# A change to a kernel

A Trainium2 kernel in Tile for eight cores. Each change is traced through the code before it is run; then its result is given, and at the end why.

## The inputs

From the reference program:

~~~python
kernel_name = 'mk_recurrent_d1_jaxref_r8_e57d2d'
~~~

The reference program's inputs, by name, type and shape, before any split over the cores:

~~~text
L0_attn_x: bfloat16 [1, 1024, 256]
L0_attn_Wq: bfloat16 [256, 256]
L0_attn_Wk: bfloat16 [256, 256]
L0_attn_Wv: bfloat16 [256, 256]
L0_attn_Wo: bfloat16 [256, 256]
L0_attn_lambda_q1: bfloat16 [16]
L0_attn_lambda_k1: bfloat16 [16]
L0_attn_lambda_q2: bfloat16 [16]
L0_attn_lambda_k2: bfloat16 [16]
L0_attn_g: bfloat16 [32]
L0_ffn_gate_w: bfloat16 [16, 256]
L0_ffn_expert_bias: bfloat16 [16]
L0_ffn_w1: bfloat16 [16, 256, 176]
L0_ffn_w2: bfloat16 [16, 176, 256]
L0_ffn_w3: bfloat16 [16, 256, 176]
L0_ffn_sw1: bfloat16 [256, 352]
L0_ffn_sw2: bfloat16 [352, 256]
L0_ffn_sw3: bfloat16 [256, 352]
~~~

## The kernel

This version passes the check below.

~~~python
import math
import concourse.bass as bass
from concourse import mybir
from concourse.libnrt import PhysicalAddress, logical_to_physical_core_id
from concourse.replica_groups import get_dma_mask_from_physical
F32 = mybir.dt.float32
BF = mybir.dt.bfloat16
ALU = mybir.AluOpType
ACTF = mybir.ActivationFunctionType
AX = mybir.AxisListType
ET = mybir.EngineType
LAMBDA_INIT = 0.8 - 0.6 * math.exp(-0.3 * 12)
EPS = 1e-5
NEG = -1.0e30
SAFE = 1e30
GROUPS = [list(range(8))]
SPIN = (15, 6, 6, 3)
SILU = (5, 6)
def input_shard_spec():
    return {"L0_attn_x": (None, ("core_a", "core_b", "hbm"), None)}
def route_to_first(arm, r):
    first = arm.logical - arm.logical % 8
    dst = logical_to_physical_core_id(first, arm.node_id_4)
    mask = get_dma_mask_from_physical(logical_to_physical_core_id(first + r, arm.node_id_4), dst)
    return PhysicalAddress.from_phys(dst, node_id=arm.node_id_4), mask, bin(mask).count("1")
def kernel(tc, ins, outs):
    nc = tc.nc
    out = outs[0]
    ins = {k: v[tuple(slice(None) for _ in v.shape)] for k, v in ins.items()}
    x = ins["L0_attn_x"]
    V, A, T, G, S = nc.vector, nc.scalar, nc.tensor, nc.gpsimd, nc.sync
    with (
        tc.sbuf_pool(name="sb", bufs=1) as sb,
        tc.psum_pool(name="ps", bufs=1) as ps,
        tc.manual_schedule(engines={ET.PE, ET.Activation, ET.DVE, ET.Pool, ET.SP}),
    ):
        def tile(shape, dt, name, **kw):
            return sb.tile(shape, dt, name=name, **kw)
        def sm(name, dt=F32, n=512):
            return ps.tile([128, n], dt, tag="sm", bufs=3, name=name)
        O2 = ps.tile([128, 512], F32, tag="O", bufs=1, name="O2")
        def after(inst, dep, why):
            tc.add_manual_dep(inst.ins, dep.ins.name,
                              mybir.DependencyInfo(mybir.DependencyClass.Sync, mybir.DependencyReason.DATA),
                              reason=why)
        xo = tile([128, 256], BF, "xo")
        wq = tile([128, 2, 256], BF, "wq")
        wk = tile([128, 2, 256], BF, "wk")
        wv = tile([128, 2, 256], BF, "wv")
        gw = tile([16, 256], BF, "gw")
        biasb = tile([128, 16], BF, "biasb")
        w1 = tile([128, 4, 1424], BF, "w1")
        w3 = tile([128, 4, 1424], BF, "w3")
        sw1 = tile([128, 704], BF, "sw1")
        sw3 = tile([128, 704], BF, "sw3")
        w2b = tile([128, 16, 256], BF, "w2b")
        w2s = tile([128, 8, 256], BF, "w2s")
        cwb = tile([128, 128], BF, "cwb")
        cwT = tile([16, 128], BF, "cwT")
        CW = [tile([128, 8, 128], BF, f"CW{i}") for i in range(2)]
        cwd = tc.dram_tile([16, 128], BF, name="cwd")
        sw2 = tile([128, 3, 256], BF, "sw2")
        wo = tile([128, 2, 256], BF, "wo")
        lamv = tile([128, 4, 16], BF, "lamv")
        gv = tile([32, 1], BF, "gv")
        spread = tile([32, 4, 32], BF, "spread")
        ident = tile([128, 128], BF, "ident")
        ones = tile([128, 128], BF, "ones")
        epsc = tile([128, 1], F32, "epsc")
        expo = tile([128, 8], F32, "expo")
        warm = tile([128, 512], BF, "warm")
        every = [tile([128, 4, 256], BF, f"every{i}") for i in range(2)]
        srcQ = [tile([128, 2, 128], BF, f"srcQ{i}") for i in range(2)]
        srcK = tile([128, 2, 128], BF, "srcK")
        srcV = tile([128, 8, 33], BF, "srcV")
        qa = tile([64, 8, 128], BF, "qa")
        ka = tile([64, 8, 128], BF, "ka")
        vA = tile([128, 8, 33], BF, "vA")
        os_ = tile([128, 8, 32], BF, "os_")
        orx = tile([128, 8, 32], BF, "orx")
        hT = tile([128, 27, 128], BF, "hT")
        def pk(name, e=None):
            s = ins[name] if e is None else ins[name][e]
            if e is None:
                return s.rearrange("(p k) c -> p k c", k=2)
            return s.rearrange("e (p k) c -> p e k c", k=2)
        def load4(g):
            e = slice(4 * g, 4 * g + 4)
            for t, n in ((w1, "L0_ffn_w1"), (w3, "L0_ffn_w3")):
                yield S.dma_start(out=t[:, g, 0:1408].rearrange("p (e k c) -> p e k c", e=4, k=2),
                                  in_=pk(n, e))
        L0, L1, L2, L3 = (load4(g) for g in range(4))
        S.dma_start(out=xo[:], in_=x[0])
        S.dma_start(out=wk[:], in_=pk("L0_attn_Wk"))
        S.dma_start(out=wq[:], in_=pk("L0_attn_Wq"))
        S.dma_start(out=wv[:], in_=pk("L0_attn_Wv"))
        next(L0)
        next(L0)
        S.dma_start(out=biasb[:], in_=ins["L0_ffn_expert_bias"].partition_broadcast(128))
        S.dma_start(out=gv[:], in_=ins["L0_attn_g"].unsqueeze(1))
        next(L1)
        V.memset(warm[:], 0.0)
        V.memset(epsc[:], EPS)
        V.memset(expo[:], -0.5)
        rl16 = tile([128, 4, 2, 2], F32, "rl16")
        okl = tile([128, 32], BF, "okl")
        flag = tile([1, 1], mybir.dt.int32, "flag")
        sqs = [tile([128, 2, 33], F32, f"sq{i}") for i in range(2)]
        for t in sqs:
            V.memset(t[:, :, 32:33], 32.0 * EPS)
        V.memset(ka[:], 1.0)
        V.memset(cwb[:], 0.0)
        V.memset(srcV[:], 1.0)
        for t in (w1, w3):
            V.memset(t[:, :, 1408:], 0.0)
        G.memset(ident[:], 0.0)
        G.affine_select(out=ident[:], in_=ident[:], compare_op=ALU.not_equal, fill=1.0,
                        base=0, pattern=[[-1, 128]], channel_multiplier=1)
        G.tensor_copy(spread[:], ident[0:32, 0:32].unsqueeze(1).to_broadcast([32, 4, 32]))
        G.memset(ones[:], 1.0)
        G.dma_start(out=gw[:], in_=ins["L0_ffn_gate_w"])
        pw = ps.tile([128, 1024], F32, tag="sp", bufs=2, name="pw")
        def spin(n):
            for _ in range(n):
                T.matmul(pw[:, 0:128], lhsT=warm[:, 0:128], rhs=warm[:, 0:128], start=True, stop=True)
        spin(SPIN[0])
        with tc.collective(replica_groups=GROUPS, shared_outs=[qa[:], ka[:], vA[:]], sems=3) as cc:
            st = tile([128, 6], F32, "st")
            mv = tile([128, 2], F32, "mv")
            rstd = tile([128, 1], F32, "rstd")
            xn = tile([128, 256], BF, "xn")
            xoT = tile([128, 2, 128], BF, "xoT")
            xrT = tile([128, 2, 128], BF, "xrT")
            gT = tile([128, 2, 16], BF, "gT")
            wqp = tile([128, 2, 2, 128], BF, "wqp")
            wkp = tile([128, 2, 2, 128], BF, "wkp")
            junk = tile([128, 1], F32, "junk")
            A.activation(junk[:], epsc[:], ACTF.Sqrt, bias=epsc[:])
            for k in range(2):
                G.tensor_copy(wkp[:, k].rearrange("p s (h d) -> p s h d", h=8),
                              wk[:, k].rearrange("p (h s d) -> p s h d", h=8, s=2))
            G.memset(w2s[:].rearrange("p a b -> p (a b)").bitcast(F32), 0.0)
            prt = sm("prt", BF, 1024)
            for k in range(2):
                T.transpose(prt[:, 128 * k : 128 * k + 128], xo[:, k::2], ident[:])
            spin(SPIN[1])
            V.bn_stats(out=st[:], in_=xo[:])
            V.bn_aggr(out=mv[:], in_=st[:])
            A.copy(xrT[:], prt[:, 0:256].rearrange("p (k t) -> p k t", k=2))
            A.activation(rstd[:], mv[:, 1:2], ACTF.Sqrt, bias=epsc[:])
            V.reciprocal(rstd[:], rstd[:])
            for k in range(2):
                A.copy(wqp[:, k].rearrange("p s (h d) -> p s h d", h=8),
                       wq[:, k].rearrange("p (h s d) -> p s h d", h=8, s=2))
            V.tensor_scalar(out=xn[:], in0=xo[:], scalar1=mv[:, 0:1], scalar2=rstd[:],
                            op0=ALU.subtract, op1=ALU.mult)
            A.activation(junk[:], epsc[:], ACTF.Exp)
            spin(SPIN[2])
            pt = sm("pt", BF, 1024)
            for k in range(2):
                T.transpose(pt[:, 128 * k : 128 * k + 128], xn[:, k::2], ident[:])
            pg = O2[:, 448:512].bitcast(BF)
            for k in range(2):
                T.transpose(pg[:, 16 * k : 16 * k + 16], gw[:, k::2], ident[0:16, 0:16])
            V.tensor_copy(xoT[:], pt[:, 0:256].rearrange("p (k t) -> p k t", k=2))
            V.tensor_copy(gT[:], pg[:, 0:32].rearrange("p (k e) -> p k e", k=2))
            spin(SPIN[3])
            pk_ = sm("pk_")
            pq_ = [ps.tile([128, 1024], F32, tag="sp", bufs=2, name="pq0"), sm("pq1")]
            for p, w in (((pk_, pk_), wkp), (pq_, wqp)):
                for i in range(2):
                    o0 = 128 * i if p[0] is p[1] else 0
                    for k in range(2):
                        T.matmul(p[i][:, o0 : o0 + 128], lhsT=w[:, k, i, :],
                                 rhs=xoT[:, k, :], start=(k == 0), stop=(k == 1))
            pv = ps.tile([128, 1024], F32, tag="sp", bufs=2, name="pv")
            for k in range(2):
                T.matmul(pv[:, 0:256], lhsT=xoT[:, k, :], rhs=wv[:, k, :], start=(k == 0), stop=(k == 1))
            for s in range(2):
                A.copy(srcK[:, s, :], pk_[:, 128 * s : 128 * s + 128])
            V.tensor_copy(srcQ[0][:, 0, :], pq_[0][:, 0:128])
            A.copy(srcQ[1][:, 0, :], pq_[1][:, 0:128])
            for s in range(2):
                ecp = V.scalar_tensor_tensor(out=srcQ[s][:, 1, :], in0=srcK[:, s, :], scalar=-1.0,
                                             in1=pq_[s][:, 0:128], op0=ALU.mult, op1=ALU.mult)
            A.copy(srcV[:, :, 0:32], pv[:, 0:256].rearrange("p (h d) -> p h d", h=8))
            pat = "R (S a) c t -> S (c a) R t"
            ik = 0
            for c in range(2):
                ik += cc.remote_dma_broadcast_einops(ka[32 * c : 32 * c + 16], srcK[:, c, :], remote_sem=cc.sems[0],
                                                     rearrange="R (S a) t -> S a R t")
            iq = 0
            for c in range(2):
                iq += cc.remote_dma_broadcast_einops(qa[32 * c : 32 * c + 32], srcQ[c][:],
                                                     remote_sem=cc.sems[1], rearrange=pat)
            iv = cc.remote_dma_broadcast_einops(vA[:], srcV[:], remote_sem=cc.sems[2], rearrange="R p S f -> S p R f")
            cc.wait_inc(cc.sems[0], ik, acquire=[ka[:]])
            cc.wait_inc(cc.sems[1], iq, acquire=[qa[:]])
            cc.wait_inc(cc.sems[2], iv, acquire=[vA[:]])
        after(next(L1), ecp, "weights behind the exchange")
        next(L2)
        for i, n in enumerate(("q1", "k1", "q2", "k2")):
            S.dma_start(out=lamv[:, i, :], in_=ins["L0_attn_lambda_" + n].partition_broadcast(128))
        next(L2)
        next(L3)
        pl = O2
        for k in range(2):
            T.matmul(pl[:, 0:16], lhsT=xrT[:, k, :], rhs=gT[:, k, :], start=(k == 0), stop=(k == 1))
        for k in range(2):
            T.matmul(pl[:, 16:32], lhsT=ones[:], rhs=gT[:, k, :], start=(k == 0), stop=(k == 1))
        lm = tile([128, 2, 16], F32, "lm")
        ls = tile([128, 2, 1], F32, "ls")
        nlam = tile([128, 1], F32, "nlam")
        gsc = tile([128, 1], F32, "gsc")
        wos = tile([128, 2, 256], BF, "wos")
        gsum = tile([128, 16], F32, "gsum")
        lg = tile([128, 16], F32, "lg")
        hr = tile([128, 1], F32, "hr")
        bias2 = tile([128, 16], F32, "bias2")
        th0 = tile([128, 16], F32, "th0")
        sc = tile([128, 16], F32, "sc")
        sel = tile([128, 16], F32, "sel")
        gs = tile([128, 8], F32, "gs")
        m8 = tile([128, 8], F32, "m8")
        gm = tile([128, 4], F32, "gm")
        mk = tile([128, 16], F32, "mk")
        m8b = tile([128, 8], F32, "m8b")
        cw = tile([128, 16], F32, "cw")
        cs_ = tile([128, 1], F32, "cs_")
        V.tensor_scalar(out=gsum[:], in0=pl[:, 16:32], scalar1=mv[:, 0:1], scalar2=None, op0=ALU.mult)
        V.tensor_scalar(out=hr[:], in0=rstd[:], scalar1=0.5, scalar2=None, op0=ALU.mult)
        V.tensor_tensor(out=lg[:], in0=pl[:, 0:16], in1=gsum[:], op=ALU.subtract)
        A.activation(th0[:], lg[:], ACTF.Tanh, scale=hr[:])
        V.tensor_scalar(out=bias2[:], in0=biasb[:], scalar1=2.0, scalar2=None, op0=ALU.mult)
        V.memset(gs[:], NEG)
        lv = lamv[:].rearrange("p (a b) d -> p a b d", b=2)
        for t in every:
            G.memset(t[:].rearrange("p r d -> p (r d)").bitcast(F32), 0.0)
        sel4 = sel[:].rearrange("p (g e) -> p g e", g=4)
        def route(i):
            if i == 0:
                V.tensor_add(sel[:], th0[:], bias2[:])
                V.tensor_scalar(out=sc[:], in0=th0[:], scalar1=1.0, scalar2=None, op0=ALU.add)
            elif i == 1:
                V.tensor_reduce(out=gs[:, 0:4], in_=sel4, axis=AX.X, op=ALU.max)
            elif i == 2:
                V.max(out=m8[:], in_=gs[:])
            elif i == 3:
                V.tensor_scalar(out=gm[:], in0=gs[:, 0:4], scalar1=m8[:, 1:2], scalar2=NEG, op0=ALU.is_lt, op1=ALU.mult)
            elif i == 4:
                V.tensor_tensor(out=mk[:].rearrange("p (g e) -> p g e", g=4), in0=sel4,
                                in1=gm[:].unsqueeze(2).to_broadcast([128, 4, 4]), op=ALU.add)
            elif i == 5:
                V.max(out=m8b[:], in_=mk[:])
            elif i == 6:
                V.scalar_tensor_tensor(out=cw[:], in0=mk[:], scalar=m8b[:, 3:4], in1=sc[:], op0=ALU.is_ge, op1=ALU.mult,
                                       accum_out=cs_[:])
            elif i == 7:
                V.reciprocal(cs_[:], cs_[:])
            else:
                V.tensor_scalar(out=cwb[:, 0:16], in0=cw[:], scalar1=cs_[:], scalar2=None, op0=ALU.mult)
        PA, U = {}, {}
        CH = {g: (4 * g, 4) for g in range(4)}
        CH.update({4: (16, 4), 5: (20, 4), 6: (24, 3)})
        def ffn_mm(g, half):
            pp = sm(("pa", "pb")[half])
            PA[g, half] = pp
            w, sw = ((w1, sw1), (w3, sw3))[half]
            for c in range(CH[g][1]):
                cs = slice(128 * c, 128 * c + 128)
                for k in range(2):
                    parts = [(0, 128)] if g not in (4, 5) else [(0, 64), (64, 64)]
                    for n, (p0, m) in enumerate(parts):
                        if g < 4:
                            lhsT = w[:, g, 352 * c + 176 * k :][:, 0:128]
                        elif g < 6:
                            e = 8 * (g - 4) + 2 * c + n
                            lhsT = w[:, e // 4, 352 * (e % 4) + 176 * k + 128 :][:, 0:64]
                        else:
                            lhsT = sw[:, 352 * k + 112 * c :][:, 0:128]
                        T.matmul(pp[p0 : p0 + m, cs], lhsT=lhsT, rhs=xoT[:, k, :], start=(k == 0), stop=(k == 1))
        TH, UU, B = {}, {}, {}
        def ffn_tanh(g):
            n = 128 * CH[g][1]
            TH[g] = tile([128, 512], BF, "th", tag="th", bufs=7)
            if g in SILU:
                A.activation(TH[g][:, 0:n], PA[g, 0][:, 0:n], ACTF.Silu)
                UU[g] = TH[g]
            else:
                A.activation(TH[g][:, 0:n], PA[g, 0][:, 0:n], ACTF.Tanh, scale=0.5)
        def ffn_evac(g):
            n = 128 * CH[g][1]
            B[g] = tile([128, 512], BF, "bs", tag="bs", bufs=7)
            if g in SILU:
                A.copy(B[g][:, 0:n], PA[g, 1][:, 0:n])
            else:
                A.activation(B[g][:, 0:n], PA[g, 1][:, 0:n], ACTF.Copy, scale=0.5)
        def ffn_u(g):
            n = 128 * CH[g][1]
            UU[g] = tile([128, 512], BF, "u", tag="u", bufs=7)
            V.scalar_tensor_tensor(out=UU[g][:, 0:n], in0=TH[g][:, 0:n], scalar=1.0, in1=PA[g, 0][:, 0:n],
                                   op0=ALU.add, op1=ALU.mult)
        def ffn_h(g):
            c0, nc_ = CH[g]
            n = 128 * nc_
            h = hT[:, c0 : c0 + nc_, :].rearrange("p k t -> p (k t)")
            b = B.get(g, PA[g, 1])
            if g in SILU or g in B:
                (G if g in H_POOL else V).tensor_tensor(out=h, in0=UU[g][:, 0:n], in1=b[:, 0:n], op=ALU.mult)
            else:
                V.scalar_tensor_tensor(out=h, in0=UU[g][:, 0:n], scalar=0.5, in1=b[:, 0:n], op0=ALU.mult, op1=ALU.mult)
        def ffn_gate(g, n, eng):
            c0, nc_ = CH[g]
            if g < 4:
                h = hT[:, c0 : c0 + 4, :]
                w = CW[g // 2][:, c0 % 8 : c0 % 8 + 4, :]
            else:
                r = slice(64 * n, 64 * n + 64)
                h = hT[r, c0 : c0 + 4, :]
                w = CW[g - 4][r, n:8:2, :]
            eng.tensor_tensor(out=h, in0=h, in1=w, op=ALU.mult)
        PCT = []
        def pct():
            PCT.append(sm("pct", BF, 1024))
            T.transpose(PCT[0][:, 0:128], cwb[:], ident[:])
        def late_loads():
            w2i = ins["L0_ffn_w2"]
            S.dma_start(out=cwd[:], in_=cwT[:])
            s2 = ins["L0_ffn_sw2"]
            def load_cw(i):
                S.dma_start(out=CW[i][:].rearrange("p e t -> p (e t)"),
                            in_=cwd[8 * i : 8 * i + 8].rearrange("e t -> (e t)").partition_broadcast(128))
            def load_w2s(n):
                S.dma_start(out=w2s[64 * n : 64 * n + 48], in_=w2i[n::2, 128:176].rearrange("e p d -> p e d"))
            next(L3)
            S.dma_start(out=sw1[:].rearrange("p (k c) -> p k c", k=2), in_=pk("L0_ffn_sw1"))
            S.dma_start(out=sw3[:].rearrange("p (k c) -> p k c", k=2), in_=pk("L0_ffn_sw3"))
            load_cw(0)
            load_cw(1)
            S.dma_start(out=w2b[:, 0:8], in_=w2i[0:8, 0:128].rearrange("e p d -> p e d"))
            S.dma_start(out=wo[:], in_=ins["L0_attn_Wo"].rearrange("(k p) c -> p k c", p=128))
            S.dma_start(out=w2b[:, 8:16], in_=w2i[8:16, 0:128].rearrange("e p d -> p e d"))
            load_w2s(0)
            load_w2s(1)
            S.dma_start(out=sw2[:], in_=bass.AP(s2.tensor, s2.offset, [[256, 128], [112 * 256, 3], [1, 256]]))
        def nlam_():
            V.tensor_scalar(out=nlam[:], in0=ls[:, 1, :], scalar1=ls[:, 0, :], scalar2=-LAMBDA_INIT,
                            op0=ALU.subtract, op1=ALU.add)
        def g_part():
            V.tensor_scalar(out=gsc[:], in0=O2[:, 440:441], scalar1=math.sqrt(32.0) * (1.0 - LAMBDA_INIT), scalar2=None, op0=ALU.mult)
        units = []
        for q in range(4):
            units.append((q, q))
            units += [(q, i) for i in range(q)]
        SP, P, O = {}, {}, {}
        def scores(u, n=0):
            q, i = units[u]
            sp = ps.tile([128, 2, 512], F32, tag="sp", bufs=2, name="sp")
            SP[u] = sp
            for _ in range(n):
                T.matmul(sp[:, 0, 0:128], lhsT=warm[:, 0:128], rhs=warm[:, 0:128], start=True, stop=True)
            for b in range(2):
                kb = 2 * i + b
                t0, n = (2 * q, 256) if not (q == i and b == 1) else (2 * q + 1, 128)
                for s in range(2):
                    r = slice(32 * s, 32 * s + 32)
                    T.matmul(sp[:, s, 256 * b : 256 * b + n], lhsT=ka[r, kb, :],
                             rhs=qa[r, t0 : t0 + n // 128, :], start=True, stop=True, skip_group_check=True)
        def expo_(u):
            q, i = units[u]
            p = tile([128, 2, 512], BF, "P", tag="P", bufs=10)
            P[u] = p
            w = 384 if q == i else 512
            A.activation(p[:, :, 0:w], SP[u][:, :, 0:w], ACTF.Exp, scale=0.25)
        def diag(u):
            q, i = units[u]
            p = P[u]
            d = p[:].rearrange("p s (b c) -> p s b c", b=2)[:, :, :, 0:128]
            G.affine_select(out=d, in_=d, compare_op=ALU.is_ge, fill=0.0, base=0,
                            pattern=[[0, 2], [0, 2], [1, 128]], channel_multiplier=-1)
        seen, LAST = {}, {}
        def pvmul(u):
            q, i = units[u]
            seen[q] = seen.get(q, 0) + 1
            first, last = seen[q] == 1, seen[q] == q + 1
            if first:
                O[q] = O2[:, 256 * (q % 2) : 256 * (q % 2) + 132].rearrange("p (a b c) -> p a b c", a=2, b=2)
            todo = [(s, b, j) for s in range(2) for b in range(2) for j in range(2) if not (i == q and b == 1 and j == 0)]
            for n, (s, b, j) in enumerate(todo):
                c = 256 * b + 128 * (j if not (i == q and b == 1) else 0)
                T.matmul(O[q][:, j, s, :], lhsT=P[u][:, s, c : c + 128], rhs=vA[:, 2 * i + b, :],
                         start=(first and n == 0), stop=(last and n == len(todo) - 1), skip_group_check=True)
        def at(n):
            return G if n in ON_POOL else V
        def post(q):
            o = O[q]
            rl = rl16[:, q].unsqueeze(3)
            on = tile([128, 2, 2, 32], F32, "on", tag="on", bufs=4)
            od = tile([128, 2, 32], F32, "od", tag="od", bufs=4)
            sq = sqs[q % 2]
            ms = tile([128, 2], F32, "ms", tag="ms", bufs=4)
            LAST[q] = od, ms
            V.reciprocal(rl, o[:, :, :, 32:33])
            yield
            V.tensor_tensor(out=on[:].rearrange("p a b c -> p (a b) c"), in0=o[:, :, :, 0:32].rearrange("p a b c -> p (a b) c"),
                            in1=rl.rearrange("p a b c -> p (a b) c").to_broadcast([128, 4, 32]), op=ALU.mult)
            yield
            V.scalar_tensor_tensor(out=od[:], in0=on[:, :, 1, :], scalar=nlam[:], in1=on[:, :, 0, :], op0=ALU.mult, op1=ALU.add)
            yield
            at(f"SQ{q}").tensor_tensor(out=sq[:, :, 0:32], in0=od[:], in1=od[:], op=ALU.mult)
            yield
            V.tensor_reduce(out=ms[:], in_=sq[:], axis=AX.X, op=ALU.add)
            yield
            G.tensor_tensor(out=ms[:], in0=ms[:], in1=expo[:, 0:2], op=ALU.pow)
            yield
            at(f"OS{q}").tensor_tensor(out=os_[:, 2 * q : 2 * q + 2, :], in0=od[:],
                                       in1=ms[:].unsqueeze(2).to_broadcast([128, 2, 32]), op=ALU.mult)
            yield
        def ymul(ks, first=False, last=False):
            halves = [slice(0, 128), slice(128, 256)] if last else [slice(0, 256)]
            for c in halves:
                for n, k in enumerate(ks):
                    m = 128 if k < 24 or k == 26 else 112
                    r = w2b[:, k, c] if k < 16 else (w2s[:, k - 16, c] if k < 24 else sw2[0:m, k - 24, c])
                    T.matmul(Y[0][:, c], lhsT=hT[0:m, k, :], rhs=r, start=first and n == 0,
                             stop=last and n == len(ks) - 1, skip_group_check=True)
        Y = []
        def guard():
            engines = [ET.PE, ET.Activation, ET.DVE, ET.Pool]
            rv = nc.values_load(flag[0:1, 0:1], engines=engines,
                                skip_runtime_bounds_check_because="only compared with a constant")
            with tc.If(rv < 128, preferred_fallthrough_block=True):
                cmask = tile([128, 128], F32, "cmask")
                selm = tile([64, 1], F32, "selm")
                NMb = tile([128, 8, 64], BF, "NMb")
                G.memset(cmask[:], 0.0)
                G.affine_select(out=cmask[:], in_=cmask[:], compare_op=ALU.is_ge, fill=NEG,
                                base=0, pattern=[[-1, 128]], channel_multiplier=1)
                V.memset(selm[:], 0.0)
                for s in range(2):
                    V.memset(selm[32 * s : 32 * s + 16], 1.0)
                V.memset(NMb[:].rearrange("p j c -> p (j c)").bitcast(F32), 0.0)
                def bank(name, dt=F32, n=1024):
                    return ps.tile([128, n], dt, tag="sp", bufs=2, name=name)
                for s in range(2):
                    for j in range(8):
                        n = 128 * (j + 1)
                        r = slice(32 * s, 32 * s + 16)
                        sp = bank("spf")
                        for c in range(0, n, 512):
                            w = min(512, n - c)
                            T.matmul(sp[:, c : c + w], lhsT=qa[r, j, :], rhs=ka[r, c // 128 : (c + w) // 128, :],
                                     start=True, stop=True)
                        V.tensor_tensor(out=sp[:, n - 128 : n], in0=sp[:, n - 128 : n], in1=cmask[:], op=ALU.add)
                        V.tensor_reduce(out=NMb[:, j, 32 * s + 16 : 32 * s + 17], in_=sp[:, 0:n], axis=AX.X,
                                        op=ALU.max, negate=True)
                px = bank("px")
                for j in range(8):
                    T.matmul(px[0:64, 128 * j : 128 * j + 128], lhsT=NMb[:, j, :], rhs=ident[:], start=True, stop=True)
                for c in range(2):
                    qh = qa[:, 4 * c : 4 * c + 4, :].rearrange("p j t -> p (j t)")
                    V.scalar_tensor_tensor(out=qh, in0=qh, scalar=selm[:], in1=px[0:64, 512 * c : 512 * c + 512],
                                           op0=ALU.mult, op1=ALU.add)
                on2 = tile([128, 2, 8, 32], F32, "on2")
                rl2 = tile([128, 8, 1], F32, "rl2")
                for s in range(2):
                    r = slice(32 * s, 32 * s + 32)
                    ot = bank("ot")
                    for kb in range(8):
                        for c in range(kb // 4, 2):
                            t0 = max(kb, 4 * c)
                            n = 512 * (c + 1) - 128 * t0
                            sp = bank("spf")
                            T.matmul(sp[:, 0:n], lhsT=ka[r, kb, :], rhs=qa[r, t0 : 4 * c + 4, :], start=True, stop=True)
                            p = tile([128, 512], BF, "P2", tag="P2", bufs=2)
                            A.activation(p[:, 0:n], sp[:, 0:n], ACTF.Exp, scale=0.25)
                            if t0 == kb:
                                G.affine_select(out=p[:, 0:128], in_=p[:, 0:128], compare_op=ALU.is_ge, fill=0.0, base=0,
                                                pattern=[[1, 128]], channel_multiplier=-1)
                            T.matmul(ot[0:33, 128 * t0 : 512 * (c + 1)], lhsT=vA[:, kb, :], rhs=p[:, 0:n],
                                     start=kb == 0, stop=kb == 4 * c + 3, skip_group_check=True)
                    oc = tile([33, 1024], BF, "oc", tag="oc", bufs=2)
                    A.copy(oc[:], ot[0:33, :])
                    tp = bank("tp", BF, 2048)
                    for j in range(8):
                        T.transpose(tp[:, 256 * j : 256 * j + 33], oc[:, 128 * j : 128 * j + 128], ident[0:33, 0:33])
                    t3 = tp[:].rearrange("p (j c) -> p j c", j=8)
                    V.reciprocal(rl2[:], t3[:, :, 32:33])
                    V.tensor_tensor(out=on2[:, s], in0=t3[:, :, 0:32], in1=rl2[:].to_broadcast([128, 8, 32]), op=ALU.mult)
                sq2 = tile([128, 8, 33], F32, "sq2")
                ms2 = tile([128, 8], F32, "ms2")
                V.memset(sq2[:, :, 32:33], 32.0 * EPS)
                V.scalar_tensor_tensor(out=on2[:, 0], in0=on2[:, 1], scalar=nlam[:], in1=on2[:, 0], op0=ALU.mult, op1=ALU.add)
                V.tensor_mul(sq2[:, :, 0:32], on2[:, 0], on2[:, 0])
                V.tensor_reduce(out=ms2[:], in_=sq2[:], axis=AX.X, op=ALU.add)
                G.tensor_tensor(out=ms2[:], in0=ms2[:], in1=expo[:], op=ALU.pow)
                V.tensor_tensor(out=os_[:], in0=on2[:, 0], in1=ms2[:].unsqueeze(2).to_broadcast([128, 8, 32]), op=ALU.mult)
                for q in LAST:
                    V.tensor_copy(LAST[q][0][:], os_[:, 2 * q : 2 * q + 2, :])
                    V.memset(LAST[q][1][:], 1.0)
                A.activation(junk[:], epsc[:], ACTF.Silu)
        ON_POOL = ('LM', 'SQ0', 'OS0', 'SQ1', 'SQ2', 'OS2', 'GT0_0', 'GT4_1', 'BD', )
        H_POOL = (0, )
        ORDER = (
            "MA0 MB0 TH0 R0 SC0 R1 EV0 SC6 U0 GV MA4 EX0 R2 MA1 H0 R3 TH4 R4 SC2 R5 TH1 R6 U4 MB4 SE0 EX6 R7 "
            "R8 U1 PV0 EX2 SE6 PCT SC1 CT MA2 RL0 H4 LM EX1 PV2 LR SC5 LS TH2 ON0 SE1 SC3 NL MB1 EX5 OD0 U2 "
            "SQ0 PV1 MA3 MS0 EX3 RL1 H1 PW0 PV5 SC4 TH3 ON1 SE3 SC9 OD1 EX4 MB3 U3 SQ1 OS0 MB2 MS1 EX9 H3 PW1 "
            "PV4 MB6 H2 SC8 GT0_0 EV6 GT4_0 SC7 EX8 PV3 GT2_0 MB5 GT4_1 OS1 RL2 EX7 ON2 MA5 OD2 GT1_0 PV6 SQ2 "
            "PV8 GT3_0 EV5 PV9 MS2 PV7 TL MA6 PW2 RL3 YA Y1 ON3 BD OD3 Y0 SQ3 OS2 MS3 FM Y2 TH5 PW3 FC GS TH6 "
            "Y3 H5 OS3"
        )
        ORDER2 = (
            "H6 TR Y4 GT5_1 GT5_0 Y6 WS PO Y5 OT PX TG SG FN"
        )
        with tc.collective(replica_groups=GROUPS, shared_outs=[orx[:]], sems=1) as cc:
            FM, INC, PO = [], [], []
            oT = tile([128, 2, 128], BF, "oT")
            gg = [tile([128, 128], F32, f"gg{h}") for h in range(2)]
            sg = [tile([128, 128], BF, f"sg{h}") for h in range(2)]
            fin = tile([128, 256], BF, "fin")
            posts = [post(q) for q in range(4)]
            ny = [0]
            def step(n):
                k, i = n[:2], n[2:]
                if n == "PCT":
                    pct()
                elif n == "CT":
                    V.tensor_copy(cwT[:], PCT[0][0:16, 0:128])
                    late_loads()
                elif n == "LM":
                    at(n).tensor_tensor(out=lm[:], in0=lv[:, :, 0, :], in1=lv[:, :, 1, :], op=ALU.mult)
                elif n == "LR":
                    V.tensor_reduce(out=ls[:], in_=lm[:], axis=AX.X, op=ALU.add)
                elif n == "TL":
                    A.activation(junk[:], epsc[:], ACTF.Silu)
                elif n == "LS":
                    A.activation(ls[:], ls[:], ACTF.Exp)
                elif n == "NL":
                    nlam_()
                elif n == "GV":
                    T.matmul(O2[:, 440:441], lhsT=spread[:].rearrange("k a m -> k (a m)"), rhs=gv[:], start=True, stop=True)
                elif n == "GS":
                    g_part()
                elif n == "WS":
                    at(n).tensor_scalar(out=wos[:], in0=wo[:], scalar1=gsc[:], scalar2=None, op0=ALU.mult)
                elif n == "BD":
                    at(n).tensor_scalar(out=okl[:, 0:16], in0=rl16[:].rearrange("p q a b -> p (q a b)"),
                                    scalar1=1.0 / SAFE, scalar2=None, op0=ALU.is_ge)
                    at(n).tensor_scalar(out=okl[:, 16:32], in0=rl16[:].rearrange("p q a b -> p (q a b)"),
                                    scalar1=SAFE, scalar2=None, op0=ALU.is_le)
                elif n == "FM":
                    FM.append(O2)
                    T.matmul(FM[0][:, 400:432], lhsT=ones[:], rhs=okl[:], start=True, stop=True)
                elif n == "FC":
                    V.tensor_reduce(out=flag[:], in_=FM[0][0:1, 400:432], axis=AX.X, op=ALU.min)
                elif n == "TR":
                    INC.append(cc.remote_dma_broadcast_einops(orx[:], os_[:], remote_sem=cc.sems[0],
                                                              rearrange="R p S f -> S p R f"))
                elif n == "PO":
                    cc.wait_inc(cc.sems[0], INC[0], acquire=[orx[:]])
                    PO.append(sm("po", BF, 1024))
                    of = orx[:].rearrange("p r f -> p (r f)")
                    for i in range(2):
                        T.transpose(PO[0][:, 128 * i : 128 * i + 128], of[:, 128 * i : 128 * i + 128], ident[:])
                elif n == "OT":
                    V.tensor_copy(oT[:], PO[0][:, 0:256].rearrange("p (k t) -> p k t", k=2))
                elif n == "PX":
                    PO.append(ps.tile([128, 2, 512], F32, tag="sp", bufs=2, name="psx"))
                    for h in range(2):
                        for i in range(2):
                            T.matmul(PO[1][:, h, 0:128], lhsT=oT[:, i, :], rhs=wos[:, i, 128 * h : 128 * h + 128],
                                     start=(i == 0), stop=(i == 1))
                elif n == "TG":
                    for h in range(2):
                        A.activation(gg[h][:], Y[0][:, 128 * h : 128 * h + 128], ACTF.Silu)
                elif n == "SG":
                    for h in range(2):
                        V.tensor_tensor(out=sg[h][:], in0=PO[1][:, h, 0:128], in1=gg[h][:], op=ALU.mult)
                elif n == "FN":
                    for h in range(2):
                        c = slice(128 * h, 128 * h + 128)
                        V.tensor_add(fin[:, c], sg[h][:], xo[:, c])
                elif n == "YA":
                    Y.append(sm("py"))
                elif k == "GT":
                    g, m = i.split("_")
                    ffn_gate(int(g), int(m), at(n))
                elif n[0] == "Y":
                    g = int(n[1:])
                    ny[0] += 1
                    ymul(range(CH[g][0], CH[g][0] + CH[g][1]), first=ny[0] == 1, last=ny[0] == 7)
                elif n[0] == "U":
                    ffn_u(int(n[1:]))
                elif n[0] == "H":
                    ffn_h(int(n[1:]))
                elif k in ("RL", "ON", "OD", "SQ", "MS", "PW", "OS"):
                    next(posts[int(i)])
                elif n[0] == "R":
                    route(int(n[1:]))
                else:
                    i = int(i)
                    {"SC": scores, "EX": expo_, "SE": diag, "PV": pvmul, "TH": ffn_tanh, "EV": ffn_evac,
                     "MA": lambda g: ffn_mm(g, 0), "MB": lambda g: ffn_mm(g, 1)}[k](i)
            for n in ORDER.split():
                step(n)
            guard()
            for n in ORDER2.split():
                step(n)
        S.dma_start(out=out[0, 0:128, :], in_=fin[:])
        with tc.collective(replica_groups=GROUPS, shared_outs=[t[:] for t in every], sems=2) as cc:
            for arm in tc.SwitchCoreId([ET.Pool]):
                me = arm.logical % 8
                if me:
                    to, mask, _ = route_to_first(arm, me)
                    cc.remote_dma(every[me // 4][:, me % 4, :], fin[:], remote_sem=cc.sems[me // 4],
                                  pid=to.pnc, routing_id=to.rid, dma_engine_mask=mask)
                else:
                    cc.wait_entry_barrier(synchronizes=[t[:] for t in every])
                    for i in range(2):
                        total = sum(route_to_first(arm, r)[2] for r in range(4 * i, 4 * i + 4) if r)
                        cc.wait_inc(cc.sems[i], total, acquire=[every[i][:]])
        orow = out[0].rearrange("(r p) d -> p r d", p=128)
        S.dma_start(out=orow[:, 1:4], in_=every[0][:, 1:4])
        S.dma_start(out=orow[:, 4:8], in_=every[1][:])
~~~

## The check

Each version is built for the chip and then run in the instruction-level simulator with its race detector on. The run must end, and the outputs must be finite and agree with the reference within bounds. A version can fail by a data race, a semaphore race, a deadlock, NaN or inf, wrong values, a read of memory that it has not written, or a refusal by the build. The simulator fills memory that was never written with NaN and refuses most reads of bytes that still belong to an earlier tile. Tile gives a tile its slot at its first write; tiles of one tag take their slots in the order in which the code first writes them, while other ready work may be reordered; a deadlock over slots is found when the kernel is built.

## Change 1, to the kernel above

~~~diff
--- before.py
+++ after.py
@@ -417,12 +417,12 @@
                                        in1=ms[:].unsqueeze(2).to_broadcast([128, 2, 32]), op=ALU.mult)
             yield
         def ymul(ks, first=False, last=False):
-            halves = [slice(0, 128), slice(128, 256)] if last else [slice(0, 256)]
-            for c in halves:
+            for b in range(2):
+                c = slice(128 * b, 128 * b + 128)
                 for n, k in enumerate(ks):
                     m = 128 if k < 24 or k == 26 else 112
                     r = w2b[:, k, c] if k < 16 else (w2s[:, k - 16, c] if k < 24 else sw2[0:m, k - 24, c])
-                    T.matmul(Y[0][:, c], lhsT=hT[0:m, k, :], rhs=r, start=first and n == 0,
+                    T.matmul(Y[0][:, b, 0:128], lhsT=hT[0:m, k, :], rhs=r, start=first and n == 0,
                              stop=last and n == len(ks) - 1, skip_group_check=True)
         Y = []
         def guard():
@@ -572,7 +572,7 @@
                                      start=(i == 0), stop=(i == 1))
                 elif n == "TG":
                     for h in range(2):
-                        A.activation(gg[h][:], Y[0][:, 128 * h : 128 * h + 128], ACTF.Silu)
+                        A.activation(gg[h][:], Y[0][:, h, 0:128], ACTF.Silu)
                 elif n == "SG":
                     for h in range(2):
                         V.tensor_tensor(out=sg[h][:], in0=PO[1][:, h, 0:128], in1=gg[h][:], op=ALU.mult)
@@ -581,7 +581,7 @@
                         c = slice(128 * h, 128 * h + 128)
                         V.tensor_add(fin[:, c], sg[h][:], xo[:, c])
                 elif n == "YA":
-                    Y.append(sm("py"))
+                    Y.append(ps.tile([128, 2, 512], F32, tag="sp", bufs=2, name="py"))
                 elif k == "GT":
                     g, m = i.split("_")
                     ffn_gate(int(g), int(m), at(n))
~~~

### Trace

1. The hunks, in order.
 - Hunk 1: `ymul` now always runs two halves `b`, each with a 128-column `c`, and writes `Y[0][:, b, 0:128]` instead of `Y[0][:, c]`.
 - Hunk 2: `TG` reads `Y[0][:, h, 0:128]`.
 - Hunk 3: `YA` takes Y from `ps.tile([128, 2, 512], F32, tag="sp", bufs=2, name="py")` instead of `sm("py")`. Tag "sp" gains a tile and tag "sm" (bufs=3) loses one.

2. Shapes and space. `[128, 2, 512]` F32 is 4096 bytes per partition, two banks, the size of the existing `sp` tiles. PSUM holds O2 1 + sm 3×1 + sp 2×2 = 8 banks, the whole buffer, as before. Nothing grows. Index `b` selects bank b of the slot, and `0:128` is 512 bytes at its start. Each matmul stays in one bank.

3. Are the written bits still right? The first Y call is `Y1` (`ny[0] == 1`), k = 4..7. For b=0, n=0 start is true on bank 0, then false for k = 5, 6, 7. For b=1, n=0 start is true on bank 1. The Trainium skill's PSUM page says a first matmul clears the bits of its own bank only, so each half has exactly one clearing matmul in its own bank. A middle call, `Y2`, has `first` false and adds into both. The last, `Y5`, is the seventh of Y1 Y0 Y2 Y3 Y4 Y6 Y5, and sets stop on its last k in each half. No other group shares those banks while Y is live. The sums are sound.

4. Operands. `w2b[:, k, c]`, `w2s[:, k-16, c]` and `sw2[0:m, k-24, c]` are 128 wide, matching the output's 128. `TG` reads h = 0, 1 into `gg[h]` [128,128]. Columns match the writes, and the k set is still 0..26 with m = 112 for 24 and 25. Values would match the old ones.

5. Who else takes tag "sp" near Y's life? In ORDER, the last scores tile is `SC7`; its reader `EX7` comes before `YA`. `EX8` and `EX9` are earlier still. Both slots are therefore released by the time `Y1` makes Y's first write. Y takes one slot, S0. No `SC` follows `YA`, so up to `guard()` there is no contention.

6. When is Y released? Its last accessor is `TG` in ORDER2. The calls `Y4`, `Y6`, `Y5` also lie in ORDER2. The order is ORDER, then `guard()`, then ORDER2, so Y keeps S0 throughout the whole guard block. The body of `tc.If` is traced and given slots at build, whatever `rv` turns out to be, and its instructions are not interleaved with the outside.

7. Guard, first part. `sp = bank("spf")` uses tag "sp", bufs 2. Trip s=0, j=0: written by matmul, read by the DVE add and reduce, released. With only S1 free, each of the 16 tiles waits for its predecessor's reduce, which depends on nothing later. The middle trip s=0, j=7 (n=1024, two matmuls) does the same. `px` then takes S1 after the last `spf`, and its readers are the two `scalar_tensor_tensor` ops. This part progresses with one slot.

8. Guard, second part, s=0. `ot = bank("ot")` gets no slot until written. kb=0, c=0: `spf` is written first and takes S1; the Exp reads it into `p` and it is released. `T.matmul(ot[0:33, ...], ...)` is ot's first write and takes S1. kb=0, c=1: a new `sp = bank("spf")` is first written and needs a slot. S0 belongs to Y and S1 to `ot`.

9. Can either be freed? `ot` is written again on this same trip with `p` from the new `spf`, and on to kb=7; its last reader is `A.copy(oc[:], ot[0:33, :])`. So `ot` waits on the new `spf`. Y waits on `TG`, after the block. Neither release can precede the requested write. Before the change Y sat in "sm", so `ot` and one `spf` fitted in two slots. Three live tiles with two slots is a cycle.

10. Does the remaining use matter? `psx` at `PX` would need a slot beside Y, which alone would fit, since `TG` need not precede it with the other slot free. `po` in "sm" has more room. No fault there.

11. Weighing. Arithmetic, banks and start flags all hold. The slot cycle between Y, `ot` and the second `spf` exists on every schedule and is met while slots are assigned, even though the inputs may never take the branch. The forecast is a deadlock over slots of tag "sp", found at build.

Verdict before the run: it deadlocks (chance of passing: 3 in 100).

### Result

The version deadlocked.

~~~text
concourse.bass_interp.DeadlockException: Deadlock detected!
Tile spf_787 (needed by I-775, BassTileConditionalBlock from kernel.py::432) is waiting for a slot of tag 'sp' of pool 'ps' (bufs=2); only 1 of that tag's slots is held (by py_719), but this control-flow block can't start until as many are free as its body uses.
If the tiles on a line above must be live at the same time, raise bufs= for their tag or give some of them another tag.
Core 0, ins I-1053, InstTensorTensor from kernel.py::309 deadlocked waiting for instruction I-775, BassTileConditionalBlock from kernel.py::432 to start in instruction I-1053
Core 0, ins I-1054, InstRemoteDMABroadcastHostgenTriggerAnt from kernel.py::557 deadlocked waiting for instruction I-1043, InstTensorTensor from kernel.py::497 to complete in instruction I-1054
Core 0, ins I-1054, InstRemoteDMABroadcastHostgenTriggerAnt from kernel.py::557 deadlocked waiting for instruction I-775, BassTileConditionalBlock from kernel.py::432 to start in instruction I-1054
Core 0, ins I-1055, InstMatmult from kernel.py::425 deadlocked waiting for instruction I-775, BassTileConditionalBlock from kernel.py::432 to start in instruction I-1055
Core 0, ins I-1056, InstMatmult from kernel.py::425 deadlocked waiting for instruction I-1055, InstMatmult from kernel.py::425 to start in instruction I-1056
Core 0, ins I-1057, InstMatmult from kernel.py::425 deadlocked waiting for instruction I-1056, InstMatmult from kernel.py::425 to start in instruction I-1057
Core 0, ins I-1060, InstMatmult from kernels/t
~~~

## Trying a fix

Steps 8 and 9 found the fault. The message's py_719 is Y, holding one of two sp slots; spf_787 belongs to block I-775, which cannot start because its body needs both, for ot and spf. Two one-bank sm tiles keep each half of Y in its own bank.

~~~diff
--- before.py
+++ after.py
@@ -423,5 +423,5 @@
                     m = 128 if k < 24 or k == 26 else 112
                     r = w2b[:, k, c] if k < 16 else (w2s[:, k - 16, c] if k < 24 else sw2[0:m, k - 24, c])
-                    T.matmul(Y[0][:, b, 0:128], lhsT=hT[0:m, k, :], rhs=r, start=first and n == 0,
+                    T.matmul(Y[b][:, 0:128], lhsT=hT[0:m, k, :], rhs=r, start=first and n == 0,
                              stop=last and n == len(ks) - 1, skip_group_check=True)
         Y = []
@@ -573,5 +573,5 @@
                 elif n == "TG":
                     for h in range(2):
-                        A.activation(gg[h][:], Y[0][:, h, 0:128], ACTF.Silu)
+                        A.activation(gg[h][:], Y[h][:, 0:128], ACTF.Silu)
                 elif n == "SG":
                     for h in range(2):
@@ -582,5 +582,5 @@
                         V.tensor_add(fin[:, c], sg[h][:], xo[:, c])
                 elif n == "YA":
-                    Y.append(ps.tile([128, 2, 512], F32, tag="sp", bufs=2, name="py"))
+                    Y.extend([sm("py0"), sm("py1")])
                 elif k == "GT":
                     g, m = i.split("_")
~~~

Both sp slots are free for the guard, and PSUM stays at 8 banks. The risk is in sm: at Y1 the tiles of MA5 and MA6 are unread, so py1 waits for TH5. TH5 needs only MA5 and earlier Activation work, so no cycle forms. TH6 then frees the third slot for po. Each bank still has one start matmul, so a pass is likely. Chance of passing: 93 in 100.

The patched version passed the check.

The pass confirms the forecast: the build finds slots for the guard and for both halves of Y, and the values agree in the simulator; the patched version was not run on a chip. The patch cures the fault, since `Y` no longer holds a slot of tag "sp" when the block is to start. It gives up the single two-bank tile in "sp", and Y now holds two of three "sm" slots until TG. No other printed place needs mending.

## Why change 1 failed

The message gives the deciding rule here: this control-flow block can't start until as many slots of tag "sp" are free as its body uses, so the count is taken at entry and not at each write inside. Before the change `Y` came from `sm("py")`. `guard()` takes no tile of tag "sm", so a `Y` that lives across it left both "sp" slots to the block.

On a chip. The build stops while the instructions are being ordered, so no program exists and nothing reaches a chip.

The trace in hindsight. The forecast was right. Steps 6, 8 and 9 decided it: `Y` outlives the guard, and `ot` plus a second `spf` need two slots more.

The mechanism inside the block is off. Step 7's "This part progresses with one slot" is false: the block does not start, so none of its 16 first-part tiles is written. Step 8's "`spf` is written first and takes S1" fails likewise. Steps 9 and 11 place the cycle between `Y`, a written `ot` and a second `spf`; the reported wait is at the block's entry, before `ot` or any `spf` holds a slot.

The recounts hold: 8 banks, k = 4..7, 16 tiles, seven Y calls. The changed version never ran, so step 3's start flags were not tried there. The patched version keeps one start matmul in each half's own bank, and its values agree with the reference.

To carry over. When a PSUM tile moves to another tag and stays live across a `tc.If`, count that tag's slots held at entry by tiles the body does not use, plus those the body uses, against `bufs`, even if the branch may never be taken.
